# A change to a kernel

A Trainium2 kernel in raw Bass. Each change is traced through the code before it is run; then its result is given, and at the end why.

## The inputs

The reference program's inputs, by name, type and shape:

~~~text
x: float32 [16, 128, 128]
ctx_1024: float32 [16, 128, 128]
mask_BxS2_bf1: bool [16, 128]
L0_xattn_W_Q: float32 [128, 128]
L0_xattn_W_K: float32 [128, 128]
L0_xattn_W_V: float32 [128, 128]
L0_xattn_W_O: float32 [128, 128]
L0_ffn_rhs: float32 [128, 128]
L1_xattn_Wq: float32 [128, 128]
L1_xattn_bq: float32 [128]
L1_xattn_Wk: float32 [128, 128]
L1_xattn_bk: float32 [128]
L1_xattn_Wv: float32 [128, 128]
L1_xattn_bv: float32 [128]
L1_xattn_Wo: float32 [128, 128]
L1_xattn_bo: float32 [128]
L1_ffn_router_w: float32 [128, 8]
L1_ffn_w_gate: float32 [8, 128, 64]
L1_ffn_w_up: float32 [8, 128, 64]
L1_ffn_w_down: float32 [8, 64, 128]
L1_ffn_ws_gate: float32 [128, 128]
L1_ffn_ws_up: float32 [128, 128]
L1_ffn_ws_down: float32 [128, 128]
~~~

## The kernel

This version passes the check below. Parts that the changes do not touch are left out, as marked.

~~~python
from contextlib import ExitStack
import numpy as np
import concourse.bass as bass
from concourse import mybir
F32 = mybir.dt.float32
F32R = mybir.dt.float32r
BF16 = mybir.dt.bfloat16
U8 = mybir.dt.uint8
ALU = mybir.AluOpType
ACT = mybir.ActivationFunctionType
AX = mybir.AxisListType
B, S, D = 16, 128, 128
GB = 4
NG = B // GB
T = GB * S
H0, DH0 = 8, 16
H1, DH1 = 16, 8
NE, FE, FS = 8, 64, 128
# ... lines 19 to 31 left out
_at = 0
for _n, _w in PACK:
    COL[_n] = (_at, _at + _w)
    _at += _w
NPACK = _at
KEPT = COL["selW"][0]
SPLITS = [COL["wo0"][0], COL["router"][0], KEPT]
# ... lines 39 to 53 stand in the diff
LAST_USES["D"][:1] = [f"MT{b}" for b in range(GB)]
BANK_OF, LAST_BANK_OF = ({use: bank for bank, uses in table.items() for use in uses} for table in (BANK_USES, LAST_USES))
def is_last(g):
    return isinstance(g, int) and g == NG - 1
def bank_of(g, use):
    return (LAST_BANK_OF if is_last(g) else BANK_OF)[use]
def upto(g, use):
    bank = bank_of(g, use)
    return g * len(BANK_USES[bank]) + (LAST_USES if is_last(g) else BANK_USES)[bank].index(use) + 1
def first_group(g):
    return isinstance(g, int) and g == 0
def wait(eng, sem, value):
    if not (isinstance(value, int) and value <= 0):
        eng.wait_ge(sem, value)
def build(nc, x_d, ctx_d, mask_d, pack_d, out_d):
    with ExitStack() as stack:
        def sb(name, shape, dt=F32):
            return stack.enter_context(nc.sbuf_tensor(name, shape, dt))
        def sem(name):
            return stack.enter_context(nc.semaphore(name))
# ... lines 74 to 98 left out
        xin, ctx = sb("xin", [128, GB, D]), sb("ctx", [128, GB, D])
        mk8 = sb("mk8", [128, GB, S], U8)
        mrow, omk, mdiag, fill = (sb(n, [128, GB, S]) for n in ("mrow", "omk", "mdiag", "fill"))
        lnst = [sb(f"lnst{i}", [128, GB, 6]) for i in range(4)]
        lnmv = [sb(f"lnmv{i}", [128, GB, 2]) for i in range(4)]
        lnve, lnrs, lnnm = ([sb(f"{n}{i}", [128, GB]) for i in range(4)] for n in ("lnve", "lnrs", "lnnm"))
        lnx = [sb(f"lnx{i}", [128, GB, D]) for i in (0, 1, 3)]
        lnx.insert(2, lnx[0])
# ... lines 107 to 113 stand in the diff
        hs = sb("hs", [128, 6, S])
        hsum = [sb(f"hsum{i}", [128, S]) for i in range(2)]
        hrec = [sb(f"hrec{i}", [128, S]) for i in range(2)]
        O0T = sb("O0T", [128, T])
        x1, x2, xb, x3, y3 = (sb(n, [128, GB, D]) for n in ("x1", "x2", "xb", "x3", "y3"))
        amax, lscale, lrec = (sb(n, [128, GB]) for n in ("amax", "lscale", "lrec"))
        qz = sb("qz", [128, GB, D])
        qT = sb("qT", [128, T], BF16)
        qres = qz
        Kh1, Kl1, Qh1, Ql1 = (sb(n, [128, T], F32R) for n in ("Kh1", "Kl1", "Qh1", "Ql1"))
# ... lines 124 to 130 stand in the diff
        MX = sb("MX", [128, 4, S], F32R)
        E1 = [sb(f"E1_{i}", [128, 4, 4, S]) for i in range(2)]
        raw = E1[1][:].rearrange("p g j q -> p (g j q)")
        raw_sel, raw_gu = raw[:, 0:NC * 128], raw[:, NC * 128:(NC + 2 * NB) * 128]
        OU = sb("OU", [128, GB, 2, S])
        Rq = sb("Rq", [128, 2, 8, 4])
        Oq = sb("Oq", [128, GB, D])
        O1T = sb("O1T", [128, T])
        T3h, T3l = sb("T3h", [128, T], F32R), sb("T3l", [128, T], F32R)
        lgs = sb("lgs", [128, T])
        tk = {n: sb(f"tk_{n}", [128, GB]) for n in ("nmax", "sum", "rec")}
        tke, tkp, rank, Wt = (sb(n, [128, GB, NE]) for n in ("tke", "tkp", "rank", "Wt"))
        ge, gt, gmix = (sb(n, [128, GB, NE, NE]) for n in ("ge", "gt", "gmix"))
        Wx = sb("Wx", [128, T], F32R)
        sg = [sb(f"sg{i}", [128, T]) for i in range(2)]
# ... lines 146 to 159 stand in the diff
        drained = {b: sem(f"drained_{b}") for b in BANK_USES}
        s_pack = [sem(f"s_pack{i}") for i in range(4)]
        s_mask, s_x, s_ctx, s_mk, s_out = sem("s_mask"), sem("s_x"), sem("s_ctx"), sem("s_mk"), sem("s_out")
        zeroed = sem("zeroed")
        cst = {n: sem("c_" + n) for n in ("ones", "act", "mf", "psT", "mcol", "psN", "mtmp", "masks", "rq",
                                          "psR", "cb", "wlo", "whi", "vs")}
        mk = {n: sem("mk_" + n) for n in ("row", "diag", "four", "fill")}
        ln = [{n: sem(f"ln{i}_{n}") for n in ("stats", "mv", "var", "rstd", "shift", "out", "out2")} for i in range(4)]
        scored0, m0_ready, biased0, exp0 = sem("scored0"), sem("m0_ready"), sem("biased0"), sem("exp0")
        hs_step, hsum_ready, hrec_ready, attn0, av0 = (sem(n) for n in ("hs_step", "hsum_ready", "hrec_ready", "attn0", "av0"))
# ... lines 170 to 177 stand in the diff
        t3h_ready = sem("t3h_ready")
        tks = {n: sem("tk_" + n) for n in ("max", "exp", "sum", "rec", "p", "gt", "ge", "mix", "max2", "rank", "w")}
        wxh_ready = sem("wxh_ready")
        y_drained = sem("y_drained")
        down_done = sem("down_done")
        def bank3(name, n=GB):
            return bank[name].rearrange("p (b d) -> p b d", b=n)
        block = stack.enter_context(nc.Block())
# ... lines 186 to 194 left out
        def _(sp):
            def load_x(g):
                if not first_group(g):
                    sp.wait_ge(drained["A0"], upto(g - 1, "O0p"))
                sp.dma_start(xin[:], x_d[bass.ts(g, GB)].rearrange("b t d -> t b d")).then_inc(s_x, 16)
            def load_ctx(g):
                if not first_group(g):
                    sp.wait_ge(mk["row"], g)
                    sp.wait_ge(full["A0"], upto(g - 1, "cfT"))
                sp.dma_start(ctx[:], ctx_d[bass.ts(g, GB)].rearrange("b t d -> t b d")).then_inc(s_ctx, 16)
                sp.dma_start(mk8[:], mask_d[bass.ts(g, GB)].partition_broadcast(128)).then_inc(s_mk, 16)
            def keys_out(g):
                sp.wait_ge(kh1_ready, g + 1)
                sp.dma_start(k_part[0], Kh1[:].bitcast(F32)).then_inc(k_written, 16)
                sp.dma_start(k_part[2], Kh1[:].bitcast(F32)).then_inc(k_written, 16)
                sp.wait_ge(drained["A1"], upto(g, "K1"))
                sp.dma_start(k_part[1], Kl1[:].bitcast(F32)).then_inc(k_written, 16)
            def keys_in(g):
                sp.wait_ge(k_written, 48 * g + 48)
# ... lines 214 to 222 stand in the diff
                sp.dma_start(q_part[2], Ql1[:].bitcast(F32)).then_inc(q_written, 16)
            def queries_in(g, b):
                if b == 0:
                    sp.wait_ge(q_written, 48 * g + 48)
                if b >= 2:
                    use = f"s{4 * b - 5}"
                    sp.wait_ge(full[BANK_OF[use]], upto(g, use))
                src = q_stack.rearrange("(w j r) t -> j r w t", w=4, j=4)
                for j in range(4):
                    sp.dma_start(QS1[24 * j:24 * j + 24, b % 2, :, j].bitcast(F32),
                                 src[j][:, :, 128 * b:128 * b + 128]).then_inc(qs1_dma[b % 2], 16)
            def store(m):
                sp.wait_ge(y_drained, m + 1)
                sp.dma_start(out_d[bass.ts(m, GB)].rearrange("b t d -> t b d"), y3[:]).then_inc(s_out, 16)
            load_x(0)
            sp.dma_start(m8[:], mask_d).then_inc(s_mask, 16)
            at = 0
            for i, end in enumerate(SPLITS):
                sp.dma_start(pack[:, at:end], pack_d[:, at:end]).then_inc(s_pack[i], 16)
                at = end
                if i == 0:
                    load_ctx(0)
            sp.dma_start(raw[:, 0:NPACK - KEPT], pack_d[:, KEPT:]).then_inc(s_pack[3], 16)
            def stage_a(g):
                keys_out(g)
                if has_next(g):
# ... lines 249 to 255 stand in the diff
                queries_in(g, 1)
            def both(g):
                queries_in(g - 1, 2)
                queries_in(g - 1, 3)
                stage_a(g)
                store(g - 1)
            def stage_c(m):
# ... lines 263 to 265 left out
            skewed(sp, stage_a, both, stage_c)
            sp.wait_ge(s_out, 16 * NG + 1)
        @block.gpsimd
        def _(pool):
            p = nc.gpsimd
            p.memset(nhalf[:], -0.5).then_inc(zeroed, 1)
            def zero(*tensors):
                for t in tensors:
                    a = t[:]
                    p.memset(a.bitcast(F32) if a.dtype == F32R else a, 0.0).then_inc(zeroed, 1)
# ... lines 276 to 278 left out
            def masks(g):
                pool.wait_ge(mk["row"], g + 1)
                wait(pool, mk["fill"], g * GB)
# ... lines 282 to 295 left out
            def bias_residual(g):
                pool.wait_ge(x2_ready, g + 1)
                pool.wait_ge(cst["cb"], 1)
                if not first_group(g):
                    pool.wait_ge(drained["C3"], upto(g - 1, "O1p1"))
                p.tensor_tensor(xb[:], x2[:], cb1[:].unsqueeze(1).to_broadcast([128, GB, D]), ALU.add).then_inc(xb_ready, 1)
            def stage_a(g):
                p.memset(ones[:], 1.0).then_inc(cst["ones"], 1)
                pool.wait_ge(zeroed, 1)
# ... lines 305 to 311 stand in the diff
                headsum(g, 0)
# ... lines 313 to 319 stand in the diff
                bias_residual(g)
                rstd(2, g)
                rstd(0, g + 1)
            def both(g):
                masks(g)
                for b in range(GB):
                    headsum(g, b)
# ... lines 327 to 336 left out
        def _(act):
            a = nc.scalar
            def wfull(use, g):
                act.wait_ge(full[bank_of(g, use)], upto(g, use))
            def normalize(i, src, g):
                act.wait_ge(ln[i]["shift"], g + 1)
                if i == 0:
                    wait(act, full["A1"], prev(g, "lnT2"))
                elif i == 1:
                    wait(act, q_int, g)
                elif i == 2:
                    act.wait_ge(full["A0"], upto(g, "lnT0"))
# ... lines 349 to 355 left out
                act.wait_ge(s_x, 16 * g + 16)
                normalize(0, xin, g)
            def a1_t(g):
                wfull("lnT0", g)
                a.copy(lnT0[:], bank["A0"]).then_inc(drained["A0"], 1)
                wfull("ctxT", g)
                a.copy(ctxT[:], bank["A1"]).then_inc(drained["A1"], 1)
# ... lines 363 to 370 stand in the diff
                for j in range(4):
                    ins = a.activation(Qm0[:, j], bank["A0"], ACT.Copy, scale=mask0[:, j:j + 1])
                ins.then_inc(drained["A0"], 1)
            def a1_v(g):
                act.wait_ge(v0_full, g + 1)
                wait(act, av0, GB * g)
                dst = bass.AP(tensor=Vm0[:].tensor, offset=0, ap=[[GB * H0 * 32, 128], [64, GB * 4], [48, 2], [1, DH0]])
                a.copy(dst, bank["O"].rearrange("p (n j d) -> p n j d", j=2, d=DH0)).then_inc(v0_drained, 1)
            def a2_exp(g, b):
# ... lines 380 to 383 left out
                a.activation(E0[b % 2][:].rearrange("p h q -> p (h q)"), scores0(g, b)[:, :], ACT.Exp, scale=0.25).then_inc(exp0, 1)
            def a3_o0(g):
                act.wait_ge(av0, GB * g + GB)
                wait(act, full["A0"], prev(g, "O0p"))
                a.copy(O0T[:], bank["O"]).then_inc(o0_drained, 1)
            def a3_ctx(g):
                wfull("cfT", g)
                wait(act, full["A1"], prev(g, "K1"))
                a.copy(cfT[:], bank["A0"]).then_inc(drained["A0"], 1)
            def a3_k1(g):
                wfull("K1", g)
                wait(act, k_written, 48 * g)
                a.activation(Kh1[:], bank["A1"], ACT.Identity, bias=const("bk1")).then_inc(kh1_ready, 1)
            def a3_km(g):
                act.wait_ge(kh1_ready, g + 1)
                for j in range(4):
                    a.activation(Km1[:, j], Kh1[:].bitcast(F32), ACT.Copy, scale=mask1[:, j:j + 1]).then_inc(km1_ready, 1)
            def a3_v1(g):
# ... lines 402 to 405 left out
                for b in range(GB):
                    dst = bass.AP(tensor=VS1[:].tensor, offset=b * H1 * 64,
                                  ap=[[GB * H1 * 64, 128], [4 * 64, 4], [72, 4], [1, DH1]])
                    src = bank["A0"][:, 128 * b:128 * b + 128].rearrange("p (w j d) -> p w j d", w=4, j=4)
                    ins = a.activation(dst, src, ACT.Copy, scale=mkeep4[:, b:b + 1])
                ins.then_inc(drained["A0"], 1)
            def a3_t2(g):
                wfull("lnT2", g)
                a.copy(lnT2[:], bank["A1"]).then_inc(drained["A1"], 1)
# ... lines 415 to 421 stand in the diff
            def c1_exp(m, u):
                use = f"s{u}"
                wfull(use, m)
                if u == 8:
                    act.wait_ge(av_even, 2 * m + 1)
                elif u == 12:
                    act.wait_ge(full["C3"], upto(m, "AV01"))
                a.activation(E1[u // 4 % 2][:, u % 4].rearrange("p j q -> p (j q)"), bank[BANK_OF[use]], ACT.Exp,
                             scale=SCALE1).then_inc(drained[BANK_OF[use]], 1)
            def c1_out(m, half):
                use = ("AV01", "AV23")[half]
                wfull(use, m)
                a.copy(OU[:, 2 * half:2 * half + 2].rearrange("p b w q -> p (b w q)"),
                       bank[BANK_OF[use]]).then_inc(drained[BANK_OF[use]], 1)
            def c2_oT(m, half):
                wfull(f"OT{half}", m)
                cols = slice(256 * half, 256 * half + 256)
                a.copy(O1T[:, cols], bank["C2"][:, cols]).then_inc(drained["C2"], 1)
            def c2_ln(m):
                normalize(3, x3, m)
            def c2_t(m):
                wfull("T3", m)
                a.copy(T3h[:], bank["C0"]).then_inc(t3h_ready, 1)
            def c2_router(m):
                wfull("lg", m)
                a.copy(lgs[0:NE, :], bank["C1"][0:NE, :]).then_inc(drained["C1"], 1)
            def c2_exp(m):
                act.wait_ge(drained["C2"], upto(m, "lgT"))
                a.activation(tke[:], tke[:], ACT.Exp).then_inc(tks["exp"], 1)
            def c2_w(m):
                wfull("WtT", m)
                a.copy(Wx[0:NE, :], bank["D"][0:NE, :]).then_inc(wxh_ready, 1)
            def c2_silu(m, i):
                wfull(f"G{i}", m)
                if i >= 2:
                    last = "U0" if i == 2 else f"W{i - 3}"
                    act.wait_ge(drained[bank_of(m, last)], upto(m, last))
                bG = bank_of(m, f"G{i}")
                a.activation(sg[i % 2][:], bank[bG], ACT.Silu).then_inc(drained[bG], 1)
            act.wait_ge(s_pack[0], 16)
            a.copy(identr[:], ident).then_inc(cst["act"], 1)
            def late_constants():
                act.wait_ge(s_pack[1], 16)
                act.wait_ge(s_pack[2], 16)
                act.wait_ge(s_pack[3], 16)
                a.copy(routerH[:], const("router"))
                a.copy(guH[:].rearrange("p k c f -> p (k c f)"), raw_gu)
                a.copy(rowM[:], const("rowM"))
                a.copy(selW[:].rearrange("p c k -> p (c k)"), raw_sel).then_inc(cst["whi"], 1)
# ... lines 471 to 477 stand in the diff
                for b in range(GB):
                    a2_exp(g, b)
                    if b == 0:
                        late_constants()
                a3_ctx(g)
                a3_o0(g)
                a3_k1(g)
                normalize(1, x1, g)
                a3_km(g)
                a3_v1(g)
                normalize(2, x2, g)
                a3_t2(g)
# ... lines 490 to 496 stand in the diff
                    for u in range(begin, end):
                        c1_exp(m, u)
                a1_q(g)
                a1_k(g)
                a2_exp(g, 0)
                a2_exp(g, 1)
# ... lines 503 to 555 left out
        def _(dve):
            v = nc.vector
            def wfull(use, g):
                dve.wait_ge(full[bank_of(g, use)], upto(g, use))
# ... lines 560 to 576 left out
            def normalize(i, src, g):
                shift(i, g)
                if i == 0 and not first_group(g):
                    dve.wait_ge(full["A1"], upto(g - 1, "lnT2"))
                elif i == 2:
                    dve.wait_ge(full["A0"], upto(g, "lnT0"))
# ... lines 583 to 586 left out
            def a1_mask(g):
                dve.wait_ge(s_mk, 16 * g + 16)
                wait(dve, mk["diag"], g)
                v.tensor_copy(mrow[:], mk8[:]).then_inc(mk["row"], 1)
            def a2_max(g, b):
# ... lines 592 to 594 left out
                v.tensor_reduce(negM0[:], scores0(g, b)[:, :].rearrange("p (h q) -> p q h", h=H0), AX.X, ALU.max,
# ... lines 596 to 605 left out
            def a3_fill(g):
                if not first_group(g):
                    dve.wait_ge(drained["A0"], upto(g - 1, "V1"))
                    dve.wait_ge(full["A0"], upto(g - 1, "cfT"))
# ... lines 610 to 616 left out
            def a3_sums(g):
                if not first_group(g):
                    dve.wait_ge(full["D"], upto(g - 1, "AV23"))
                dst = bass.AP(tensor=VS1[:].tensor, offset=32, ap=[[GB * H1 * 64, 128], [H1 * 64, GB], [256, 4], [65, 4]])
                src = mkeep4[:].unsqueeze(2).unsqueeze(3).to_broadcast([128, GB, 4, 4])
                v.tensor_copy(dst, src).then_inc(ones1_ready, 1)
            def a3_k1(g):
                dve.wait_ge(kh1_ready, g + 1)
                wait(dve, k_written, 48 * g)
                v.scalar_tensor_tensor(out=Kl1[:], in0=bank["A1"], scalar=const("bk1"), in1=Kh1[:].bitcast(F32),
                                       op0=ALU.add, op1=ALU.subtract).then_inc(drained["A1"], 1)
            def a3_x1(g):
                wfull("O0p", g)
                v.tensor_tensor(x1[:], bank3("A0"), xin[:], ALU.add).then_inc(drained["A0"], 1)
            def a3_stats1(g):
                dve.wait_ge(drained["A0"], upto(g, "O0p"))
                stats(1, x1, g)
            def a3_quant(g):
                dve.wait_ge(ln[1]["out"], g + 1)
                dve.wait_ge(ln[1]["out2"], g + 1)
                v.tensor_reduce(amax[:], lnx[1][:], AX.X, ALU.max, apply_absolute_value=True).then_inc(q_amax, 1)
# ... lines 638 to 645 left out
            def a3_qT(g):
                wfull("qT", g)
                v.tensor_scalar(qT[:], bank["A1"], -MAGIC, None, ALU.add).then_inc(drained["A1"], 1)
            def a3_x2(g):
                wfull("qmm", g)
                for b in range(GB):
                    ins = v.scalar_tensor_tensor(out=qres[:, b], in0=bank3("A0")[:, b], scalar=lscale[:, b:b + 1],
                                                 in1=rscale[:], op0=ALU.mult, op1=ALU.mult)
                ins.then_inc(drained["A0"], 1)
                dve.wait_ge(drained["A0"], upto(g, "qmm"))
                wait(dve, xb_ready, g)
                v.tensor_tensor(x2[:], x1[:], qres[:], ALU.add).then_inc(x2_ready, 1)
            def a3_stats2(g):
                dve.wait_ge(x2_ready, g + 1)
                stats(2, x2, g)
            def a3_q1(g):
                dve.wait_ge(qh1_ready, g + 1)
# ... lines 663 to 672 stand in the diff
                    wfull("MT", m)
                else:
                    wfull(f"MT{b}", m)
                    if b > 0:
                        wfull(f"s{4 * b - 1}", m)
                src = bank["D"][0:64, 0:128].unsqueeze(1).to_broadcast([64, 4, 128])
                v.tensor_tensor(MX[0:64], src, maskM[0:64].unsqueeze(2).to_broadcast([64, 4, 128]),
                                ALU.mult).then_inc(drained["D"], 1)
            def c2_rec(m, half):
                use = f"TO{half}"
                wfull(use, m)
                ps = bank[BANK_OF[use]].rearrange("p (n c) -> p n c", n=8)
                v.reciprocal(Rq[:, half], ps[:, :, 32:36]).then_inc(rec1, 1)
                dve.wait_ge(rec1, 2 * m + half + 1)
                out = Oq[:, 2 * half:2 * half + 2].rearrange("p b (n j d) -> p (b n) j d", j=4, d=DH1)
                v.tensor_tensor(out, ps[:, :, 0:32].rearrange("p n (j d) -> p n j d", j=4),
                                Rq[:, half].unsqueeze(3).to_broadcast([128, 8, 4, DH1]),
                                ALU.mult).then_inc(drained[BANK_OF[use]], 1)
            def c2_x3(m, half):
                use = f"O1p{half}"
                wfull(use, m)
                dve.wait_ge(xb_ready, m + 1)
                pair = slice(2 * half, 2 * half + 2)
                v.tensor_tensor(x3[:, pair], bank3("C3")[:, pair], xb[:, pair], ALU.add).then_inc(drained["C3"], 1)
                dve.wait_ge(drained["C3"], upto(m, use))
                for b in (2 * half, 2 * half + 1):
                    ins = v.bn_stats(lnst[3][:, b], x3[:, b])
                ins.then_inc(ln[3]["stats"], 1)
                if half:
                    dve.wait_ge(ln[3]["stats"], 2 * m + 2)
                    aggregate(3, m)
            def c2_t(m):
                dve.wait_ge(t3h_ready, m + 1)
                v.tensor_tensor(T3l[:], bank["C0"], T3h[:].bitcast(F32), ALU.subtract).then_inc(drained["C0"], 1)
            def c2_soft(m):
                wfull("lgT", m)
                lg = bank3("C2")[:, :, 0:NE]
                v.tensor_reduce(tk["nmax"][:], lg, AX.X, ALU.max, negate=True).then_inc(tks["max"], 1)
                dve.wait_ge(tks["max"], m + 1)
                v.tensor_tensor(tke[:], lg, tk["nmax"][:].unsqueeze(2).to_broadcast([128, GB, NE]), ALU.add)\
                    .then_inc(drained["C2"], 1)
            def c2_topk(m):
                dve.wait_ge(tks["exp"], m + 1)
                v.tensor_reduce(tk["sum"][:], tke[:], AX.X, ALU.add).then_inc(tks["sum"], 1)
# ... lines 717 to 726 left out
            def c2_keep(m):
# ... lines 728 to 733 left out
                v.tensor_reduce(rank[:], gt[:], AX.X, ALU.add).then_inc(tks["rank"], 1)
# ... lines 735 to 737 left out
            def c2_w(m):
                dve.wait_ge(wxh_ready, m + 1)
                v.tensor_tensor(Wx[32:32 + NE, :], bank["D"][0:NE, :], Wx[0:NE, :].bitcast(F32),
                                ALU.subtract).then_inc(drained["D"], 1)
            def c2_hidden(m, i):
                bG, bU = bank_of(m, f"G{i}"), bank_of(m, f"U{i}")
                dve.wait_ge(drained[bG], upto(m, f"G{i}"))
# ... lines 745 to 749 left out
            def c2_weigh(m, i):
                n, bU = NB * m + i, bank_of(m, f"U{i}")
# ... lines 752 to 755 left out
                v.tensor_tensor(hid[i % 2][:], sg[i % 2][:], bank["D"], ALU.mult).then_inc(drained["D"], 1)
            def c2_out(m):
                dve.wait_ge(down_done, NB * m + NB)
                dve.wait_ge(s_out, 16 * m + 1)
                v.tensor_tensor(y3[:], bank3("O"), x3[:], ALU.add).then_inc(y_drained, 1)
            def setup():
# ... lines 762 to 764 left out
                v.tensor_copy(mcol[:], bank["C0"][:, 0:B]).then_inc(cst["mcol"], 1)
                dve.wait_ge(cst["psN"], 1)
                dve.wait_ge(cst["mcol"], 1)
                v.tensor_scalar(mtmp[:, 0], bank["C1"][:, 0:B], 1.0, None, ALU.max).then_inc(cst["mtmp"], 1)
                v.tensor_scalar(mtmp[:, 2], bank["C1"][:, 0:B], 0.5, None, ALU.is_lt).then_inc(cst["mtmp"], 1)
# ... lines 770 to 775 left out
            def setup2():
                dve.wait_ge(s_pack[1], 16)
                v.tensor_reduce(rtmp[:, 0:1], const("rhsT"), AX.X, ALU.max, apply_absolute_value=True).then_inc(cst["rq"], 1)
# ... lines 779 to 787 left out
            def setup2_end():
                dve.wait_ge(cst["psR"], 1)
                v.tensor_scalar(rhsq[:], bank["C2"][:, 0:128], -MAGIC, None, ALU.add)
                v.tensor_copy(rscale[:], bank["C2"][:, 128:256])
                v.tensor_tensor(cb1[:], bank["C2"][:, 256:384], const("bo1"), ALU.add).then_inc(cst["cb"], 1)
# ... lines 793 to 802 left out
            def stage_a(g):
# ... lines 804 to 823 left out
                a3_stats1(g)
                a3_k1(g)
                normalize(1, x1, g)
                a3_quant(g)
                a3_qT(g)
                a3_x2(g)
                a3_stats2(g)
# ... lines 831 to 847 stand in the diff
                a3_fill(g)
                a2_max(g, 2)
                a2_norm(g, 1)
                a2_max(g, 3)
                a2_norm(g, 2)
                a2_norm(g, GB - 1)
                c2_rec(m, 0)
# ... lines 855 to 880 left out
                c2_hidden(m, 3)
                c2_weigh(m, 3)
                c2_hidden(m, 4)
                a3_q1(g)
                c2_weigh(m, 4)
                if has_next(g):
                    normalize(0, xin, g + 1)
# ... lines 888 to 895 stand in the diff
                c2_x3(m, 0)
                c2_x3(m, 1)
                normalize(3, x3, m)
                c2_t(m)
                c2_soft(m)
                c2_topk(m)
                c2_keep(m)
# ... lines 903 to 910 left out
        def _(pe):
            t = nc.tensor
            def claim(use, g):
                bk = bank_of(g, use)
                if bk in ("A0", "A1") or (LAST_USES if is_last(g) else BANK_USES)[bk].index(use) > 0:
                    wait(pe, drained[bk], upto(g, use) - 1)
                return bank[bk]
            def done(ins, use, g=None):
                ins.then_inc(full[bank_of(g, use)], 1)
            def wdrained(use, g):
                pe.wait_ge(drained[bank_of(g, use)], upto(g, use))
            def turn(use, src, g):
                ps = claim(use, g)
                for b in range(GB):
                    ins = t.transpose(ps[:, 128 * b:128 * b + 128], src[:, b], ident)
                done(ins, use)
            def project(use, w, xT, g):
                ps = claim(use, g)
                done(t.matmul(ps, w, xT, start=True, stop=True), use)
# ... lines 930 to 935 left out
            def a1_p(g):
                wdrained("lnT0", g)
                project("Q0", const("wq0"), lnT0[:], g)
                wdrained("ctxT", g)
                project("K0", const("wk0"), ctxT[:], g)
            def a1_v(g):
                ps = bank["O"]
# ... lines 943 to 946 left out
            def a2_scores(g, b):
                n = GB * g + b
                if b == 0:
                    pe.wait_ge(drained["A0"], upto(g, "Q0"))
                    pe.wait_ge(drained["A1"], upto(g, "K0"))
                elif not first_group(g):
                    pe.wait_ge(exp0, n)
                elif b > 1:
                    pe.wait_ge(exp0, n - 1)
                else:
# ... lines 957 to 963 stand in the diff
                pe.wait_ge(m0_ready, n + 1)
                mv = negM0[:].unsqueeze(1).to_broadcast([128, 4, S])
                for k in range(2):
                    ins = t.matmul(scores0(g, b)[:, 512 * k:512 * k + 512], identr[:], mv, start=False, stop=True,
                                   skip_group_check=True)
                ins.then_inc(biased0, 1)
            def a2_av(g, b):
# ... lines 971 to 974 left out
                cols = slice(128 * b, 128 * b + 128)
                for j in range(2):
                    for p in range(4):
                        ins = t.matmul(bank["O"][32 * p:32 * p + 32, cols], Vm0[:, b, 2 * p + j, :], E0[b % 2][:, 2 * p + j, :],
                                       start=(j == 0), stop=(j == 1), tile_position=(0, 32 * p))
                ins.then_inc(av0, 1)
            def a3_ctx(g):
                pe.wait_ge(mk["fill"], GB * g + GB)
                pe.wait_ge(exp0, GB * g + GB)
                ps = claim("cfT", g)
                for b in range(GB):
                    ins = t.matmul(ps[:, 128 * b:128 * b + 128], ctx[:, b], fill[:, b], start=True, stop=True)
                done(ins, "cfT")
            def a3_k1(g):
                wdrained("cfT", g)
                project("K1", const("wk1"), cfT[:], g)
            def a3_v1(g):
                ps = claim("V1", g)
# ... lines 993 to 995 left out
                done(ins, "V1")
            def a3_o0(g):
                pe.wait_ge(o0_drained, g + 1)
                ps = claim("O0p", g)
# ... lines 1000 to 1002 left out
                done(ins, "O0p")
# ... lines 1004 to 1006 left out
            def a3_qmm(g):
                wdrained("qT", g)
                ps = claim("qmm", g)
                for b in range(GB):
                    ins = t.matmul(ps[:, 128 * b:128 * b + 128], qT[:, 128 * b:128 * b + 128], rhsq[:], start=True, stop=True)
                done(ins, "qmm")
            def a3_t2(g):
                pe.wait_ge(ln[2]["out"], g + 1)
                pe.wait_ge(ln[2]["out2"], g + 1)
                turn("lnT2", lnx[2], g)
# ... lines 1017 to 1033 stand in the diff
            def c1_scores(m, u):
                b, G = divmod(u, 4)
                cols = slice(128 * b, 128 * b + 128)
                if u == 0:
                    pe.wait_ge(ks1_dma, 16 * m + 16)
                    if not is_last(m):
                        wdrained("MT", m)
                if G == 0:
                    if is_last(m):
                        wdrained(f"MT{b}", m)
                    pe.wait_ge(qs1_dma[b % 2], 128 * m + 64 * (b // 2) + 64)
                ps = claim(f"s{u}", m)
                t.matmul(ps, KS1[:, G, cols], QS1[:, b % 2, G].rearrange("r j q -> r (j q)"), start=True, stop=False)
                done(t.matmul(ps, rowM[:, u:u + 1].to_broadcast([128, 128]), MX[:].rearrange("p j q -> p (j q)"), start=False, stop=True), f"s{u}")
            def c1_av(m, b):
                for u in range(4 * b + 1, 4 * b + 4):
                    wdrained(f"s{u}", m)
                use = ("AV01", "AV23")[b // 2]
                if b == 0:
                    pe.wait_ge(ones1_ready, m + 1)
                    wdrained("V1", m)
                if b % 2 == 0:
                    claim(use, m)
                for w in range(2):
                    cols = slice(256 * (b % 2) + 128 * w, 256 * (b % 2) + 128 * w + 128)
                    for j in range(4):
                        for k in range(2):
                            G = 2 * w + k
                            ins = t.matmul(bank[BANK_OF[use]][64 * k:64 * k + 64, cols], VS1[:, b, 4 * G + j, :],
                                           E1[b % 2][:, G, j, :], start=(j == 0), stop=(j == 3), tile_position=(0, 64 * k))
                if b % 2:
                    done(ins, use)
                else:
                    ins.then_inc(av_even, 1)
            def c2_back(m, half):
                wdrained(("AV01", "AV23")[half], m)
                use = f"TO{half}"
                ps = claim(use, m)
                for n in range(4):
                    ins = t.transpose(ps[:, 128 * n:128 * n + 128], OU[:, 2 * half + n // 2, n % 2], ident)
                done(ins, use)
            def c2_oT(m, half):
                wdrained(f"TO{half}", m)
                ps = claim(f"OT{half}", m)
                for b in (2 * half, 2 * half + 1):
                    ins = t.transpose(ps[:, 128 * b:128 * b + 128], Oq[:, b], ident)
                done(ins, f"OT{half}")
            def c2_o(m, half):
                wdrained(f"OT{half}", m)
                ps = claim(f"O1p{half}", m)
                for b in (2 * half, 2 * half + 1):
                    ins = t.matmul(ps[:, 128 * b:128 * b + 128], O1T[:, 128 * b:128 * b + 128], const("wo1"),
                                   start=True, stop=True)
                done(ins, f"O1p{half}")
            def c2_t(m):
                pe.wait_ge(ln[3]["out"], m + 1)
                pe.wait_ge(ln[3]["out2"], m + 1)
                turn("T3", lnx[3], m)
# ... lines 1092 to 1095 left out
            def c2_router(m):
                wdrained("T3", m)
                ps = claim("lg", m)
                done(split_product(ps[0:NE, :], routerH[:], routerL[:]), "lg")
            def c2_lgT(m):
                wdrained("lg", m)
                ps = claim("lgT", m)
                for b in range(GB):
                    ins = t.transpose(ps[:, 128 * b:128 * b + 128], lgs[:, 128 * b:128 * b + 128], ident)
                done(ins, "lgT")
            def c2_wT(m):
                pe.wait_ge(tks["w"], m + 1)
                ps = claim("WtT", m)
                for b in range(GB):
                    ins = t.transpose(ps[0:NE, 128 * b:128 * b + 128], Wt[:, b], ident)
                done(ins, "WtT")
            def c2_gate(m, i):
                use = f"G{i}"
                done(split_product(claim(use, m), guH[:, 0, (i - 1) % NB], guL[:, 0, (i - 1) % NB]), use, m)
            def c2_up(m, i):
                use = f"U{i}"
                done(split_product(claim(use, m), guH[:, 1, (i - 1) % NB], guL[:, 1, (i - 1) % NB]), use, m)
            def c2_w(m, i):
                if i == 1:
                    wdrained("WtT", m)
                ps = claim(f"W{i - 1}", m)
                done(t.matmul(ps, selW[:, i - 1], Wx[:], start=True, stop=True), f"W{i - 1}")
            def c2_down(m, i):
                c = (i - 1) % NB
                if i == 0:
                    wdrained("U0", m)
                    pe.wait_ge(o0_drained, min(m + 2, NG) if isinstance(m, int) else m + 2)
                else:
                    wdrained(f"W{i - 1}", m)
                for b in range(GB):
                    ins = t.matmul(bank["O"][:, 128 * b:128 * b + 128], hid[i % 2][:, 128 * b:128 * b + 128], down[:, c, :],
                                   start=(i == 0 and b == 0), stop=(i == NB - 1), skip_group_check=True)
                ins.then_inc(down_done, 1)
            def setup():
                pe.wait_ge(s_pack[0], 16)
                pe.wait_ge(cst["mf"], 1)
                t.transpose(bank["C0"][:, 0:B], mf[:], ident[0:B, 0:B]).then_inc(cst["psT"], 1)
                pe.wait_ge(cst["mcol"], 1)
                pe.wait_ge(cst["ones"], 1)
                t.matmul(bank["C1"][:, 0:B], ones[:], mcol[:], start=True, stop=True).then_inc(cst["psN"], 1)
            def setup2():
                pe.wait_ge(cst["rq"], 6)
                t.transpose(bank["C2"][:, 0:128], rq[:, 0], ident)
                t.transpose(bank["C2"][:, 128:256], rq[:, 1], ident)
                t.matmul(bank["C2"][:, 256:384], y3[:, 0], const("wo1"), start=True, stop=True).then_inc(cst["psR"], 1)
# ... lines 1146 to 1171 left out
                pe.wait_ge(cst["wlo"], 1)
            def c2_blocks(m, i):
                c2_w(m, i)
                if i + 1 < NB:
                    c2_gate(m, i + 1)
                    c2_up(m, i + 1)
                c2_down(m, i)
# ... lines 1179 to 1197 stand in the diff
                scores(0, 3)
                a2_scores(g, 2)
                scores(3, 5)
                a2_av(g, 0)
                scores(5, 6)
                a2_bias(g, 2)
                c1_av(m, 0)
# ... lines 1205 to 1242 left out
                c2_down(m, 2)
                c2_w(m, 3)
                c2_gate(m, 4)
                a3_q1(g)
                c2_up(m, 4)
                c2_down(m, 3)
                c2_blocks(m, 4)
# ... lines 1250 to 1262 stand in the diff
                    if b in (1, 2):
                        c1_av(m, b - 1)
                c2_back(m, 0)
                c1_av(m, 2)
                c2_oT(m, 0)
                c1_av(m, GB - 1)
                c2_o(m, 0)
# ... lines 1270 to 1290 left out
def kernel(x, ctx_1024, mask_BxS2_bf1, L0_xattn_W_Q, L0_xattn_W_K, L0_xattn_W_V, L0_xattn_W_O, L0_ffn_rhs,
# ... lines 1292 to 1297 left out
    def experts_in(w, ws):
        return np.concatenate([arr(w).transpose(1, 0, 2).reshape(D, NE * FE), arr(ws)], axis=1)
    def experts_out(w, ws):
        return np.concatenate([arr(w).reshape(NC, 128, D), arr(ws)[None]], axis=0).transpose(1, 0, 2).reshape(128, NB * D)
# ... lines 1302 to 1305 left out
    parts = {
        "ident": np.eye(128, dtype=f),
        "wq0": arr(L0_xattn_W_Q).T, "wk0": arr(L0_xattn_W_K).T,
        "wv01": np.concatenate([arr(L0_xattn_W_V).T, arr(L1_xattn_Wv).T], axis=1),
        "mask0": (p[:, None] // DH0 % 4 == j4).astype(f), "mask1": (p[:, None] // DH1 % 4 == j4).astype(f),
        "bq1": arr(L1_xattn_bq)[:, None], "bk1": arr(L1_xattn_bk)[:, None], "bv1": arr(L1_xattn_bv)[:, None],
        "wo0": arr(L0_xattn_W_O).T, "rhsT": arr(L0_ffn_rhs).T,
        "wq1": arr(L1_xattn_Wq).T, "wk1": arr(L1_xattn_Wk).T, "wo1": arr(L1_xattn_Wo).T,
        "bo1": np.broadcast_to(arr(L1_xattn_bo), (128, D)),
# ... lines 1315 to 1330 left out
    ins = [nc.dram_tensor("in_" + n, arrays[n].shape, mybir.dt.from_np(arrays[n].dtype), kind="ExternalInput").ap() for n in _INS]
    out = nc.dram_tensor("out", (B, S, D), F32, kind="ExternalOutput").ap()
# ... lines 1333 to 1335 left out
~~~

## The check

Each version is built for the chip and then run in the instruction-level simulator with its race detector on. The run must end, and the outputs must be finite and agree with the reference within bounds. A version can fail by a data race, a semaphore race, a deadlock, NaN or inf, wrong values, a read of memory that it has not written, or a refusal by the build. The simulator fills memory that was never written with NaN and refuses most reads of bytes that still belong to an earlier tile.

## Change 1, to the kernel above

~~~diff
--- before.py
+++ after.py
@@ -39,15 +39,14 @@
 BANK_USES = {
     "A0": ["lnT0", "Q0", "cfT", "O0p", "V1", "qmm", "Q1"],
     "A1": ["ctxT", "K0", "K1", "qT", "lnT2"],
-    "C0": [f"max{u}" for u in range(0, 16, 4)] + [f"s{u}" for u in range(0, 16, 3)] + ["T3", "G0", "G2", "G4"],
-    "C1": [f"max{u}" for u in range(1, 16, 4)] + [f"s{u}" for u in range(1, 16, 3)] + ["TO1", "lg", "G1", "G3"],
-    "C2": [f"max{u}" for u in range(2, 16, 4)] + [f"s{u}" for u in range(2, 16, 3)] + ["OT0", "OT1", "lgT", "U0", "U2", "U4"],
-    "C3": [f"max{u}" for u in range(3, 16, 4)] + ["AV01", "TO0", "O1p0", "O1p1", "U1", "U3"],
+    "C0": [f"max{p}" for p in range(0, 8, 2)] + [f"s{u}" for u in range(0, 16, 3)] + ["T3", "G0", "G2", "G4"],
+    "C1": [f"s{u}" for u in range(1, 16, 3)] + ["TO1", "lg", "G1", "G3"],
+    "C2": [f"max{p}" for p in range(1, 8, 2)] + [f"s{u}" for u in range(2, 16, 3)] + ["OT0", "OT1", "lgT", "U0", "U2", "U4"],
+    "C3": ["AV01", "TO0", "O1p0", "O1p1", "U1", "U3"],
     "D": ["MT", "AV23", "WtT", "W0", "W1", "W2", "W3"],
 }
 LAST_USES = {bank: [use for use in uses if use[:3] != "max"] for bank, uses in BANK_USES.items()}
-LAST_USES["A0"] += [f"max{u}" for u in range(0, 16, 2)]
-LAST_USES["A1"] += [f"max{u}" for u in range(1, 16, 2)]
+LAST_USES["A0"] += [f"max{p}" for p in range(8)]
 for _use, _from, _to in (("G2", "C0", "A0"), ("U2", "C2", "A1")):
     LAST_USES[_from].remove(_use)
     LAST_USES[_to].append(_use)
@@ -107,7 +106,7 @@
         lnT0, ctxT, cfT = (sb(n, [128, T]) for n in ("lnT0", "ctxT", "cfT"))
         lnT2 = lnT0
         Qm0 = sb("Qm0", [128, 4, T])
-        Kg0 = sb("Kg0", [128, 2, T])
+        Kg0 = sb("Kg0", [128, T])
         Vm0 = sb("Vm0", [128, GB, H0, 32])
         negM0 = sb("negM0", [128, S], F32R)
         E0 = [sb(f"E0_{i}", [128, H0, S]) for i in range(2)]
@@ -124,7 +123,6 @@
         KS1 = sb("KS1", [96, 4, T], F32R)
         QS1 = sb("QS1", [96, 2, 4, 4, S], F32R)
         Km1 = sb("Km1", [128, 4, T], F32R)
-        Qg1 = sb("Qg1", [128, 4, T], F32R)
         VS1 = sb("VS1", [128, GB, H1, 64])
         negM1 = sb("negM1", [128, 128])
         pause, warm = sb("pause", [128, 1]), sb("warm", [128, 1])
@@ -146,14 +144,16 @@
         hid = [sb(f"hid{i}", [128, T]) for i in range(2)]
         psA = stack.enter_context(nc.psum_tensor("psA", [128, 1024], F32))
         bank = {"A0": psA[:, 0:512], "A1": psA[:, 512:1024]}
-        for n in ("C0", "C1", "C2", "C3", "D", "O"):
-            if n == "C0":
-                psC = stack.enter_context(nc.psum_tensor("psC", [128, 1024], F32))
-                bank["C0"], bank["C1"] = psC[:, 0:512], psC[:, 512:1024]
-            elif n != "C1":
-                bank[n] = stack.enter_context(nc.psum_tensor("ps" + n, [128, 512], F32))[:, :]
+        psC = stack.enter_context(nc.psum_tensor("psC", [128, 1024], F32))
+        bank["C0"], bank["C1"] = psC[:, 0:512], psC[:, 512:1024]
+        psE = stack.enter_context(nc.psum_tensor("psE", [128, 1024], F32))
+        bank["C2"], bank["C3"] = psE[:, 0:512], psE[:, 512:1024]
+        for n in ("D", "O"):
+            bank[n] = stack.enter_context(nc.psum_tensor("ps" + n, [128, 512], F32))[:, :]
         def scores0(g, b):
             return psC if first_group(g) and b % 2 else psA
+        def pair_of(m, p):
+            return psA if is_last(m) else (psC, psE)[p % 2]
         k_stack, q_stack = (nc.dram_tensor(n, (3 * D, T), F32).ap() for n in ("k_stack", "q_stack"))
         k_part, q_part = (a.rearrange("(p s) t -> s p t", s=3) for a in (k_stack, q_stack))
         full = {b: sem(f"full_{b}") for b in BANK_USES}
@@ -170,8 +170,7 @@
         o0_drained, v0_full, v0_drained = sem("o0_drained"), sem("v0_full"), sem("v0_drained")
         q_amax, q_scale, q_rec, q_int = (sem(n) for n in ("q_amax", "q_scale", "q_rec", "q_int"))
         x2_ready, xb_ready = sem("x2_ready"), sem("xb_ready")
-        kh1_ready, km1_ready, qh1_ready, qg1_dma, ones1_ready = (sem(n) for n in ("kh1_ready", "km1_ready", "qh1_ready",
-                                                                                  "qg1_dma", "ones1_ready"))
+        kh1_ready, km1_ready, qh1_ready, ones1_ready = (sem(n) for n in ("kh1_ready", "km1_ready", "qh1_ready", "ones1_ready"))
         k_written, q_written, ks1_dma = sem("k_written"), sem("q_written"), sem("ks1_dma")
         qs1_dma = [sem(f"qs1_dma{i}") for i in range(2)]
         rec1, av_even = sem("rec1"), sem("av_even")
@@ -214,9 +213,6 @@
                 sp.dma_start(KS1[:].bitcast(F32), k_stack.rearrange("(w r) t -> r w t", w=4)).then_inc(ks1_dma, 16)
             def queries_out(g):
                 sp.wait_ge(qh1_ready, g + 1)
-                for G in range(4):
-                    r = slice(32 * G, 32 * G + 32)
-                    sp.dma_start(Qg1[r, G, :].bitcast(F32), Qh1[r, :].bitcast(F32)).then_inc(qg1_dma, 16)
                 for part in range(2):
                     sp.dma_start(q_part[part], Qh1[:].bitcast(F32)).then_inc(q_written, 16)
                 sp.wait_ge(drained["A0"], upto(g, "Q1"))
@@ -249,7 +245,7 @@
                     load_ctx(g + 1)
                     load_x(g + 1)
                 if first_group(g):
-                    sp.wait_ge(zeroed, 9)
+                    sp.wait_ge(zeroed, 7)
                 queries_out(g)
                 keys_in(g)
                 queries_in(g, 0)
@@ -305,7 +301,7 @@
                 p.memset(y3[:], 0.0).then_inc(s_out, 1)
                 rstd(0, g)
                 pool.wait_ge(s_pack[0], 16)
-                zero(Kg0, Vm0)
+                zero(Vm0)
                 masks(g)
                 pool.wait_ge(cst["ones"], 1)
                 zero(negM1, MX, lgs, Wx)
@@ -313,7 +309,6 @@
                 headsum(g, 1)
                 headsum(g, 2)
                 headsum(g, 3)
-                zero(Qg1)
                 zero(QS1)
                 rstd(1, g)
                 pool.wait_ge(s_pack[1], 16)
@@ -363,8 +358,7 @@
             def a1_k(g):
                 wfull("K0", g)
                 wait(act, biased0, GB * g)
-                a.copy(Kg0[0:64, 0], bank["A1"][0:64])
-                a.copy(Kg0[64:128, 1], bank["A1"][64:128]).then_inc(drained["A1"], 1)
+                a.copy(Kg0[:], bank["A1"]).then_inc(drained["A1"], 1)
             def a1_q(g):
                 wfull("Q0", g)
                 wait(act, biased0, GB * g)
@@ -415,7 +409,6 @@
             def a3_q1(g):
                 wfull("Q1", g)
                 wait(act, q_written, 48 * g)
-                wait(act, qg1_dma, 64 * g)
                 a.activation(Qh1[:], bank["A0"], ACT.Identity, bias=const("bq1")).then_inc(qh1_ready, 1)
             def warm_exp():
                 a.activation(warm[:], ident[:, 0:1], ACT.Exp)
@@ -471,7 +464,7 @@
             def stage_a(g):
                 a1_ln(g)
                 a1_t(g)
-                act.wait_ge(zeroed, 3)
+                act.wait_ge(zeroed, 2)
                 a1_q(g)
                 a1_k(g)
                 a1_v(g)
@@ -490,7 +483,7 @@
                 a3_q1(g)
                 a1_ln(g + 1)
                 a1_t(g + 1)
-                act.wait_ge(zeroed, 9)
+                act.wait_ge(zeroed, 7)
             def both(g):
                 m = g - 1
                 def exps(begin, end):
@@ -663,10 +656,10 @@
                 wait(dve, q_written, 48 * g)
                 v.scalar_tensor_tensor(out=Ql1[:], in0=bank["A0"], scalar=const("bq1"), in1=Qh1[:].bitcast(F32),
                                        op0=ALU.add, op1=ALU.subtract).then_inc(drained["A0"], 1)
-            def b_max(m, u):
-                use = f"max{u}"
+            def b_max(m, p):
+                use = f"max{p}"
                 wfull(use, m)
-                v.tensor_reduce(negM1[:, 4 * u:4 * u + 4], bank[bank_of(m, use)].rearrange("p (j k) -> p j k", j=4), AX.X,
+                v.tensor_reduce(negM1[:, 8 * p:8 * p + 8], pair_of(m, p)[:, :].rearrange("p (j k) -> p j k", j=8), AX.X,
                                 ALU.max, negate=True).then_inc(drained[bank_of(m, use)], 1)
             def b_mx(m, b=None):
                 if b is None:
@@ -831,17 +824,17 @@
                 a1_stats(g + 1)
                 normalize(2, x2, g)
                 normalize(0, xin, g + 1)
-                dve.wait_ge(zeroed, 9)
+                dve.wait_ge(zeroed, 7)
                 a3_q1(g)
             def both(g):
                 m = g - 1
                 def maxima(begin, end):
-                    for u in range(begin, end):
-                        b_max(m, u)
+                    for p in range(begin, end):
+                        b_max(m, p)
                 a1_mask(g)
-                maxima(0, 10)
+                maxima(0, 5)
                 a2_max(g, 0)
-                maxima(10, 16)
+                maxima(5, 8)
                 a2_max(g, 1)
                 b_mx(m)
                 a2_norm(g, 0)
@@ -888,8 +881,8 @@
                 c2_out(m)
             def stage_c(m):
                 for b in range(GB):
-                    for u in range(4 * b, 4 * b + 4):
-                        b_max(m, u)
+                    b_max(m, 2 * b)
+                    b_max(m, 2 * b + 1)
                     b_mx(m, b)
                 c2_rec(m, 0)
                 c2_rec(m, 1)
@@ -957,7 +950,8 @@
                     pe.wait_ge(cst["mtmp"], 2)
                 cols = slice(128 * b, 128 * b + 128)
                 for k in range(2):
-                    ins = t.matmul(scores0(g, b)[:, 512 * k:512 * k + 512], Kg0[:, k, cols], Qm0[:, :, cols], start=True, stop=True)
+                    half = slice(64 * k, 64 * k + 64)
+                    ins = t.matmul(scores0(g, b)[:, 512 * k:512 * k + 512], Kg0[half, cols], Qm0[half, :, cols], start=True, stop=True)
                 ins.then_inc(scored0, 1)
             def a2_bias(g, b):
                 n = GB * g + b
@@ -1017,17 +1011,20 @@
             def a3_q1(g):
                 wdrained("lnT2", g)
                 project("Q1", const("wq1"), lnT2[:], g)
-            def b_scores(m, u):
-                b, G = divmod(u, 4)
+            def b_scores(m, p):
+                b, half = divmod(p, 2)
                 cols = slice(128 * b, 128 * b + 128)
-                if u == 0:
-                    pe.wait_ge(qg1_dma, 64 * m + 64)
+                if p == 0:
+                    pe.wait_ge(qh1_ready, m + 1)
                     pe.wait_ge(km1_ready, 4 * m + 4)
-                ps = claim(f"max{u}", m)
-                done(t.matmul(ps, Qg1[:, G, cols], Km1[:, :, cols], start=True, stop=True), f"max{u}", m)
+                claim(f"max{p}", m)
+                for k in range(2):
+                    r = slice(64 * half + 32 * k, 64 * half + 32 * k + 32)
+                    ins = t.matmul(pair_of(m, p)[:, 512 * k:512 * k + 512], Qh1[r, cols], Km1[r, :, cols], start=True, stop=True)
+                done(ins, f"max{p}", m)
             def b_turn(m, b=None):
-                for u in range(12, 16) if b is None else (4 * b + 2, 4 * b + 3):
-                    wdrained(f"max{u}", m)
+                for p in (6, 7) if b is None else (2 * b + 1,):
+                    wdrained(f"max{p}", m)
                 use = "MT" if b is None else f"MT{b}"
                 ps = claim(use, m)
                 done(t.transpose(ps[:, 0:128], negM1[:], ident), use, m)
@@ -1179,19 +1176,18 @@
             def both(g):
                 m = g - 1
                 def maxima(begin, end):
-                    for u in range(begin, end):
-                        b_scores(m, u)
+                    for p in range(begin, end):
+                        b_scores(m, p)
                 def scores(begin, end):
                     for u in range(begin, end):
                         c1_scores(m, u)
                 a1_p(g)
-                maxima(0, 6)
+                maxima(0, 4)
                 a1_v(g)
-                maxima(6, 10)
                 a2_scores(g, 0)
-                maxima(10, 13)
+                maxima(4, 7)
                 a2_bias(g, 0)
-                maxima(13, 16)
+                maxima(7, 8)
                 a2_scores(g, 1)
                 b_turn(m)
                 a2_bias(g, 1)
@@ -1250,13 +1246,13 @@
                 if has_next(g):
                     a1(g + 1)
             def stage_c(m):
-                for u in range(4):
-                    b_scores(m, u)
+                b_scores(m, 0)
+                b_scores(m, 1)
                 b_turn(m, 0)
                 for b in range(GB):
                     for u in range(4 * b, 4 * b + 4):
-                        if b + 1 < GB:
-                            b_scores(m, u + 4)
+                        if b + 1 < GB and u % 2 == 0:
+                            b_scores(m, u // 2 + 2)
                         c1_scores(m, u)
                     if b + 1 < GB:
                         b_turn(m, b + 1)
~~~

### Trace

1. The hunks in order.
- `BANK_USES`: eight pair uses. `max0,2,4,6` are counted on C0 and `max1,3,5,7` on C2. C1 and C3 lose theirs, and the last group lists `max0..7` on A0.
- `Kg0` becomes [128, T], and `Qg1` goes.
- PSUM: `psE` [128, 1024] holds C2 and C3. `pair_of` picks psC, psE or, in the last group, psA.
- Semaphore `qg1_dma` and its four DMAs per group go.
- `zeroed` thresholds go 9→7 and 3→2. `zero(Kg0, Vm0)` becomes `zero(Vm0)`, and `zero(Qg1)` goes.
- ACT `a1_k` is one whole copy. `a3_q1` loses its `qg1_dma` wait.
- DVE `b_max` reduces 1024 columns to 8. Its loops run in pairs.
- PE `a2_scores` contracts 64 rows, and `b_scores` makes two 32-row matmuls from `Qh1`. `b_turn` waits on pairs, and both schedules change.

2. PSUM space. psA, psC and psE take 2 banks each, and D and O one each, for 8 × 2 KiB in all. This is exactly the PSUM of a partition. Each matmul writes 512 fp32, one bank. SBUF only shrinks.

3. Arithmetic of `b_scores`. For p = 2b+half, row start is 64·half+32k = 32G with G = 2·half+k, so u = 4b+G = 2p+k.
- p=0: rows 0 and 32. p=3 (b=1, half=1): rows 64 and 96. p=7: b=3, rows 64 and 96.
- The old `Qg1[r, G]` held `Qh1[r]` only in rows 32G..32G+31 and zero elsewhere, so the dropped products were zeros.
- `b_max` writes columns 8p+4k+j = 4u+j, the old places; p=7 writes 56..63. `b_mx` reads rows 0..63 of the transpose, unchanged.

4. Are the new operands legal? `Qh1[r, cols]` is [32,128] and `Km1[r, :, cols]` is [32,4,128]. Both are F32R, start at the same partition, and are written as F32R by ACT. The Trainium skill's TensorE page gives 0/32/64/96 as row positions taken from the operands' start partitions, so 96 is among them. No `tile_position` is passed here, unlike `a2_av`; the builder's derivation for start 96 is not printed, which leaves a small doubt. The output starts at partition 0. `Kg0[half, cols]` starts at 0 and 64.

5. Could two row tiles meet in one bank? The PSUM page warns that different row tiles may not write one bank at the same time.
- p=0: rows 0 to C0, rows 32 to C1. p=1: rows 64 to C2, rows 96 to C3. p=2 returns to C0 only after `wait(pe, drained["C0"], upto-1)`, which counts `max0`; DVE read both banks by then.
- `a2_scores` writes 0:512 from rows 0..63 and 512:1024 from rows 64..127, two banks. `a2_bias` revisits them after `m0_ready`.
No meeting exists. One increment on the second matmul suffices, since the TensorE page states that concurrent matmuls complete in program order.

6. C1 and C3 are written by pairs counted on C0 and C2. Does anything hold their next writer?
- C1: `s1` is now index 0, so `claim` does not wait. PE has earlier run `s0`, index 4 on C0, whose claim needs `max6` drained. `b_turn` also waited on `max6` and `max7`. That read covered C1.
- C3: `AV01` is index 0 too. `b_turn` on the same PE already waited for `max7`, the last reader of C2 and C3.
- `max0` and `max1` have index 0. Before them PE ran `c2_down(m-1, 4)`, whose `wdrained("W3")` follows `c2_weigh(4)` on DVE. That follows hidden blocks 3 and 4, so G3 in C1 and U3 in C3 were also consumed.
- The first group's odd scores in psC were consumed before `a3_ctx`, which waits for `exp0` at 4.

7. Last group, m=3, psA. A0's list is `lnT0 … Q1, max0..7, G2`.
- `max0` waits until Q1 is drained. A1's last use `lnT2` was drained before PE issued `a3_q1`, by `wdrained("lnT2", g)`.
- Each following pair waits for the one before, read across both banks.
- `G2` in A0 waits for `max7`. `U2` in A1 counts only `lnT2`, but `b_turn(3)` waited for `max7` on PE earlier.
The counts use `g * len(BANK_USES)` plus the LAST index; each pair increments `full` and `drained` once, so they agree.

8. Deadlock in `both`?
- PE issues max0..3, `a1_v`, scores 0, max4..6, bias 0, max7, scores 1, turn, bias 1. DVE runs max0..4, `a2_max(0)`, max5..7, `a2_max(1)`, `b_mx`.
- max4 needs max2 drained and max6 needs max4; both precede `a2_max(0)` on DVE. max5 needs max3.
- Bias 0 needs `a2_max(0)`, whose scores are already issued. max7 needs max5, which DVE reaches next. Scores 1 needs `exp0` after bias 0. `b_turn` needs 6 and 7, both before `a2_max(1)`.
Nothing waits backwards.

9. Deadlock in `stage_c`? PE: max0, max1, turn 0; then at u=0 max2, at u=2 max3, then turn 1. DVE: max0, max1, `b_mx(0)`, max2, max3, `b_mx(1)`. `b_mx(0)` needs only MT0, issued before PE wants max2 drained. `b_mx(1)` needs MT1 and `s3`, both issued before PE waits on MT1. For b=2 pairs 6 and 7 go out; for b=3 none. DVE does not overwrite `negM1` during a turn, since `b_mx` waits for that turn's `full`.

10. `Qh1` lifetime. PE now reads it directly.
- Producer: `pe.wait_ge(qh1_ready, m + 1)` at p=0; ACT increments it once per group.
- Overwrite: ACT `a3_q1(g)` needs `wfull("Q1", g)`. PE's Q1 of g follows every `b_scores(m)` on an in-order engine, so the reads are finished.
- The stack DMAs are still covered by `q_written` at 48·g, so removing `qg1_dma` leaves no reader uncovered.
- `Km1` is overwritten after `kh1_ready`, which follows K1 on PE, after the maxima.

11. `zeroed`. Now nhalf 1, Vm0 2, then negM1, MX, lgs, Wx 6, QS1 7. The waits at 2 and 7 name Vm0 and QS1 exactly. The old sum 1+2+4+1+1 = 9 shows no increment hidden elsewhere. All come from Pool. `a1_k` writes all of `Kg0`, so its memset is not needed; `biased0` at 4·g protects its overwrite. `Kg0[half]` against `Qm0[half]` drops only products with the old zeros. Whether an omitted line waits on an old threshold cannot be read.

12. Weighing. The riskiest access is PE's uncounted write of C1 or C3 after a pair; it closes at `wdrained(f"max{p}", m)` in `b_turn`, with `s0`'s claim beside it. Reuse of `Qh1` closes at `wfull("Q1", g)`. No fault was found. The remaining doubt is a build refusal of the implicit row tile at partition 96. The forecast is that the check is passed.

Verdict before the run: it passes the check (chance of passing: 83 in 100).

### Result

The version passed the check. It also gave the right result on a Trainium2 chip.

## Why change 1 passed

A near version failed with a data race:

~~~text
PsumBankConflict: PSUM bank conflict (core 0): PE WRITE(psO) and the earlier DVE READ(psO) both use PSUM bank 7, partitions 0-31, and nothing orders them: the earlier instruction is DVE instruction #233 and engine PE is only synchronized with DVE instructions through #232.
Prior Instruction I-1517 : DVE TensorTensor wait:S[s_out]>=R[DVE_tmp_1514] out=[dt.float32@y3_set:[[512, 128], [1, 512]]] in=[dt.float32@psO_set:[[512, 128], [1, 512]], dt.float32@x3_set:[[512, 128], [1, 512]]] op=AluOpType.add  update:S[y_drained]++1
[cut]
~~~

From that version to this one:

~~~diff
--- before.py
+++ after.py
@@ -1183,7 +1183,6 @@
                         c1_scores(m, u)
                 a1_p(g)
-                maxima(0, 2)
+                maxima(0, 4)
                 a1_v(g)
-                maxima(2, 4)
                 a2_scores(g, 0)
                 maxima(4, 7)
~~~

The place that could most easily have broken is bank O. PE's `a1_v(g)` writes it, while DVE's `c2_out`, the last printed call of the preceding `both`, reads it: `v.tensor_tensor(y3[:], bank3("O"), x3[:], ALU.add)`.

What orders them is `maxima(0, 4)` before `a1_v(g)`. `max0` and `max1` have index 0 in C0 and C2, so `claim` does not wait for them. `max2` has index 1 in C0, so `wait(pe, drained[bk], upto(g, use) - 1)` waits until `max0` is drained. DVE runs `b_max(m, 0)` after that `c2_out` on its strict FIFO (VectorE's, by the PSUM page), so the increment also covers the read of O.

The near version ran only `maxima(0, 2)` before `a1_v(g)`, and neither claim waits. Its message names a PE write of psO against the earlier DVE TensorTensor that reads psO and x3 and increments y_drained, which is `c2_out`. PE was synchronized only through DVE #232, and the read is #233. The PE instruction is cut from the message, but only `a1_v` stands between the near version's two calls, and every later PE write of O in that `both` follows the claim of `max2`, so it is `a1_v`.

The deciding rule, that one bank needs ordered accesses, is in the message and on the PSUM page. The older kernel had `maxima(0, 6)`, where `max4` waited for `max0`.

The trace in hindsight. The forecast was right, but the trace did not close the real risk: bank O is never followed from `c2_out` to `a1_v`. Step 8 lists "PE issues max0..3, `a1_v`" and tests only for deadlock. Step 12 calls the C1/C3 writes riskiest. Steps 6 and 7 support the pass for the pair banks. The result settles step 4's doubt about the implicit row tile at partition 96: the build took it and the chip result was right. It also ends step 11's doubt about omitted lines waiting on an old threshold, as far as this run reached. The before-kernel's sum of 9 recounts correctly.

To carry over. When uses are regrouped or reordered, the first claim that waits can move behind another write on that engine (outside A0 and A1, each bank's index-0 use skips the wait in `claim`); check which writes, in other banks such as O, relied on that wait to cover an earlier read.
